# A change to a kernel

A Trainium2 kernel in raw Bass. Each change is traced through the code before it is run; then its result is given, and at the end why.

## The inputs

From the reference program:

~~~python
kernel_name = 'mk_pixart_seq_d2_seqx_r2_0ed7fa'
~~~

The reference program's inputs, by name, type and shape:

~~~text
x: float32 [8, 224, 512]
cond_1024: float32 [8, 512]
ctx_1024: float32 [8, 750, 512]
L0_xcond_ln1_w: float32 [1024, 512]
L0_xcond_ln1_b: float32 [1024]
L0_xcond_ln2_w: float32 [1024, 512]
L0_xcond_ln2_b: float32 [1024]
L0_xcond_ln3_w: float32 [1024, 512]
L0_xcond_ln3_b: float32 [1024]
L0_xcond_qkv_w: float32 [1536, 512]
L0_xcond_sa_out_w: float32 [512, 512]
L0_xcond_q_w: float32 [512, 512]
L0_xcond_k_w: float32 [512, 512]
L0_xcond_v_w: float32 [512, 512]
L0_xcond_ca_out_w: float32 [512, 512]
L0_xcond_ffn_w1: float32 [2048, 512]
L0_xcond_ffn_b1: float32 [2048]
L0_xcond_ffn_w2: float32 [512, 2048]
L0_xcond_ffn_b2: float32 [512]
L1_xcond_W_mod: float32 [512, 3072]
L1_xcond_b_mod: float32 [3072]
L1_xcond_W_qkv: float32 [512, 1536]
L1_xcond_b_qkv: float32 [1536]
L1_xcond_W_proj: float32 [512, 512]
L1_xcond_b_proj: float32 [512]
L1_xcond_W_qc: float32 [512, 512]
L1_xcond_b_qc: float32 [512]
L1_xcond_W_kvc: float32 [512, 1024]
L1_xcond_b_kvc: float32 [1024]
L1_xcond_W_cproj: float32 [512, 512]
L1_xcond_b_cproj: float32 [512]
L1_xcond_W_mlp1: float32 [512, 2048]
L1_xcond_b_mlp1: float32 [2048]
L1_xcond_W_mlp2: float32 [2048, 512]
L1_xcond_b_mlp2: float32 [512]
~~~

## The kernel

This version passes the check below. Parts that the changes do not touch are left out, as marked.

~~~python
from contextlib import ExitStack
import numpy as np
import concourse.bass as bass
from concourse import mybir
F32 = mybir.dt.float32
F32R = mybir.dt.float32r
BF16 = mybir.dt.bfloat16
ALU = mybir.AluOpType
ACT = mybir.ActivationFunctionType
AX = mybir.AxisListType
B, N, D = 8, 224, 512
NC = 750
H, HD = 16, 32
FF = 2048
P = 128
KT = D // P
TT, TP = 2, 112
HG = P // HD
NG = H // HG
SCALE = HD ** -0.5
STACK = 3 * HD
STACKM = STACK + 2
CHUNK = 1024
SWAP = [(i + HD // 2) % HD for i in range(HD)]
CREDIT = 16
class Tally:
    def __init__(self, sem):
        self.sem, self.base, self.per = sem, CREDIT, 0
    def at(self, rnd, n):
        rnd, ahead = rnd if isinstance(rnd, tuple) else (rnd, 0)
        return rnd * self.per + (self.base + ahead * self.per + n)
class Signals:
    def __init__(self, nc, ctx):
        def new(name):
            self.all[name] = Tally(ctx.enter_context(nc.semaphore(name)))
            return self.all[name]
        self.all = {}
        self.const = new("const")
        self.c_in = new("c_in")
        self.c_silu = new("c_silu")
        self.m_raw0 = new("m_raw0")
        self.m_raw1 = new("m_raw1")
        self.tr_full = new("tr_full")
        self.tr_free = new("tr_free")
        self.mod_rows = new("mod_rows")
        self.gates_out = new("gates_out")
        self.w_raw0 = new("w_raw0")
        self.w_raw1 = new("w_raw1")
        self.w_hi = new("w_hi")
        self.w_lo = new("w_lo")
        self.x_in = new("x_in")
# ... lines 52 to 61 stand in the diff
        self.ln_var = new("ln_var")
        self.rstd = new("rstd")
        self.xn_ready = new("xn_ready")
        self.cstats = new("cstats")
        self.cvar = new("cvar")
        self.crstd = new("crstd")
        self.cn_ready = new("cn_ready")
        self.ctx_full, self.ctx_free = new("ctx_full"), new("ctx_free")
        self.x_full, self.x_free = new("x_full"), new("x_free")
        self.f_full, self.f_free = new("f_full"), new("f_free")
        self.v_full, self.v_free = new("v_full"), new("v_free")
        self.y_full, self.y_free = new("y_full"), new("y_free")
        self.xm_ready = new("xm_ready")
        self.xm_hi = new("xm_hi")
        self.xm_lo = new("xm_lo")
        self.cx_hi = new("cx_hi")
        self.f_cos = new("f_cos")
        self.f_sin = new("f_sin")
        self.f_flat = new("f_flat")
        self.f_hi = new("f_hi")
        self.f_lo = new("f_lo")
        self.max_full = new("max_full")
        self.max_free = new("max_free")
        self.m_rows = new("m_rows")
        self.m_top = new("m_top")
        self.m_ready = new("m_ready")
        self.shift_full = new("shift_full")
        self.shift_free = new("shift_free")
        self.s_full = new("s_full")
# ... lines 91 to 116 left out
def f32(ap):
    return ap.bitcast(F32)
# ... lines 119 to 122 left out
def weight_chunks(w, hi, lo):
    rows, cols = w.shape
    wv = w.rearrange("(k p) n -> p k n", p=P)
    step = next(c for c in (CHUNK, 768, 512) if cols % c == 0)
    return [(wv[:, k, c:c + step], hi[:, k, c:c + step], lo[:, k, c:c + step])
            for k in range(rows // P) for c in range(0, cols, step)]
# ... lines 129 to 144 left out
def modulation(nc, s, t, io):
# ... lines 146 to 149 left out
    NV = len(chunks)
    with ExitStack() as ctx:
        def sb(name, shape, dt=F32):
            return ctx.enter_context(nc.sbuf_tensor(name, shape, dt))
        raw = sb("mod_raw", [P, 2, KT, D])
        cond = sb("cond", [P, 2, KT, B])
        rows = sb("mod_rows_sb", [B, NV, D])
        bias = sb("mod_bias", [B, NV, D])
        ps_rows = ctx.enter_context(nc.psum_tensor("ps_rows", [B, 2, D], F32))
        ps_vec = ctx.enter_context(nc.psum_tensor("ps_vec", [P, NV, KT, B], F32))
        s.plan(m_raw0=16 * NV // 2, m_raw1=16 * NV // 2, c_in=32 + 16 * 4, tr_full=NV, tr_free=NV, mod_rows=1,
             const=CONSTS, c_silu=1, gates_out=32)
        block = ctx.enter_context(nc.Block())
        @block.sync
        def _(sp):
# ... lines 165 to 177 left out
            for g, v in enumerate((8, 11)):
                sp.dma_start(io["gates"][g], rows[:, v, :]).then_inc(s.gates_out.sem, 8 * 2)
# ... lines 180 to 185 left out
        def _(pe):
# ... lines 187 to 198 left out
            for v in range(NV):
                for k in range(KT):
                    mm = pe.transpose(ps_vec[:, v, k, :], rows[:, v, k * P:(k + 1) * P], t.ident[0:B, 0:B])
            mm.then_inc(s.mod_rows.sem, 1)
        @block.vector
        def _(dve):
            dve.wait_ge(s.c_in.sem, s.c_in.at(0, 96))
            for i in range(NV):
                dve.wait_ge(s.tr_full.sem, s.tr_full.at(0, i + 1))
                dve.tensor_tensor(rows[:, i, :], ps_rows[:, i % 2, :], bias[:, i, :], ALU.add).then_inc(s.tr_free.sem, 1)
            dve.wait_ge(s.mod_rows.sem, s.mod_rows.at(0, 1))
            for ln, sc, sh in ((0, 0, 1), (1, 2, 3), (2, 4, 5), (3, 7, 6), (5, 10, 9)):
                dve.tensor_scalar(t.mod[:, ln, 0], ps_vec[:, sc], 1.0, None, ALU.add)
                dve.tensor_copy(t.mod[:, ln, 1], ps_vec[:, sh])
# ... lines 213 to 220 left out
def constants(pool, s, t):
    pool.memset(t.ident[:], 0.0).then_inc(s.const.sem, 1)
    pool.wait_ge(s.const.sem, s.const.at(0, 1))
    pool.affine_select(out=t.ident[:], in_=t.ident[:], compare_op=ALU.not_equal, fill=1.0, base=0,
# ... lines 225 to 251 left out
class Attention:
    def __init__(self, cross, layer):
        self.cross, self.layer = cross, layer
        self.keys = NC if cross else N
# ... lines 256 to 258 left out
        self.kcols = [(0, 376), (376, 750)] if cross else [(0, N)]
        self.fu = len(self.kcols) + 1
        self.mu = HG * (4 if cross else 1)
        self.gs = 1 if cross else 2
        self.fills = NG // self.gs // 2
        self.rope = layer == 0
        self.per_kind = dict(ctx=8 * cross, x=2, f=NG * self.fu, v=self.tiles, y=TT)
        body = [w for g in range(NG) for w in self.step(g)] + [(0, ("y", i)) for i in range(TT)]
        self.prologue = self.ring(self.prepare(), [None, None])
        self.rest = self.tail
        before = [(db - 1, e) for db, e in [w for w in body if w[1][0] in self.per_kind][-2:]]
        self.body = self.ring(body, before)
        self.last = self.ring([w for w in body if w[0] == 0], before)
    def nth(self, e):
        return e[1] * self.fu + e[2] if e[0] == "f" else e[1]
    def ring(self, events, before):
        used, out = list(before), []
        for db, e in events:
            if e[0] in self.per_kind:
                if e[0] not in ("f", "v") or e[-1] == 0:
                    used.append((db, e))
                out.append((db, e, len(used) % 2, used[-3]))
            else:
                out.append((db, e, None, None))
        self.tail = used[-2:]
        assert len(used) % 2 == 0
        return out
    def f(self, g, u):
        return [("f", g, u, k) for k in range(KT)]
    def v(self, *tiles):
        return [("v", i, k) for i in tiles for k in range(KT)]
    def prepare(self):
        m = [("m", 0, u) for u in range(self.mu)]
        half = self.mu // 2
        out = [("cln",)] * self.cross + [("ctx", i) for i in range(8 if self.cross else 0)]
        out += [("ln",)] + [("x", i) for i in range(2)]
        def group(g):
            fs = [self.f(g, u) for u in range(self.fu)]
            hs = [[("h", g, u)] for u in range(self.fu)]
            if self.cross:
# ... lines 299 to 305 stand in the diff
    def step(self, g):
        def mark(events, ahead=0):
            return [(ahead, e) for e in events]
        def weave(main, fill):
            out, n = [], 0
            for i, e in enumerate(main):
                out.append(e)
                while n < len(fill) * (i + 1) // len(main):
                    out.append(fill[n])
                    n += 1
            return out
        mg, md = (g + 1) % NG, (g + 1) // NG
        m = mark([("m", mg, u) for u in range(self.mu)], md)
        t0 = mark([("t", mg, 0)], md)
        t1 = mark([("t", g, 1)])
        s = [mark([("s", g, c, j) for j in range(HG)]) for c in range(self.pairs)]
        e = mark([("e", g, c) for c in range(self.pairs)])
        v = mark([("a", g, c) for c in range(self.pairs)])
        o, d = mark([("o", g)]), mark([("d", g)])
        if not self.cross:
            x = mark([("x", 0), ("x", 1)], 1)
            fh = [mark(self.f(i, 0) + self.f(i, 1), 1) for i in range(NG)]
            h = [mark([("h", i, 0), ("h", i, 1)], 1) for i in range(NG)]
            main = s[0][:2] + t1 + s[0][2:3] + m[:1] + s[0][3:] + m[1:2]
            tail = m[2:] + t0 + e + v + o + d
            if g == 0:
                return main + m[2:] + mark([("ln",)], 1) + t0 + e + v + x + weave(o + d, fh[0][:4]) + fh[0][4:] + h[0]
            if g == 1:
                return weave(main, fh[1]) + h[1] + tail
# ... lines 335 to 357 stand in the diff
    biased = layer == 1
    pre = "c" if cross else "s"
    with ExitStack() as ctx:
        def sb(name, shape, dt=F32):
            return ctx.enter_context(nc.sbuf_tensor(f"{pre}{layer}_{name}", shape, dt))
        def psum(name, shape):
            return ctx.enter_context(nc.psum_tensor(f"{pre}{layer}_ps_{name}", shape, F32))
        names = dict(k="wk", q="wq", v="wv", o="wo")
        W = {}
        if cross:
            srcs = {n: io[f"{'c' if cross else 's'}{layer}_{n}"] for n in ("wk", "wv", "wq", "wo")}
            for n in srcs:
                W[n] = (sb(n + "_hi", [P, KT, D], F32R), sb(n + "_lo", [P, KT, D], F32R))
            chunks = [c for n in ("wk", "wv", "wq", "wo") for c in weight_chunks(srcs[n], *W[n])]
        else:
            wq = (sb("qkv_hi", [P, KT, 3 * D], F32R), sb("qkv_lo", [P, KT, 3 * D], F32R))
            W["wq"], W["wk"], W["wv"] = [tuple(h[:, :, i * D:(i + 1) * D] for h in wq) for i in range(3)]
            W["wo"] = (sb("wo_hi", [P, KT, D], F32R), sb("wo_lo", [P, KT, D], F32R))
            chunks = weight_chunks(io[f"s{layer}_qkv"], *wq) + weight_chunks(io[f"s{layer}_wo"], *W["wo"])
        craw_all = sb("craw", [P, 6, D]) if cross else None
        stage = craw_all[:, 0:4].rearrange("p (s a) n -> p s (a n)", s=2) if cross else sb("stage", [P, 2, CHUNK])
        xa = sb("xa", [TP, TT, D])
        res = sb("res", [TP, TT, D])
        stt, mv, rs = sb("st", [P, 8, 6]), sb("mv", [P, 8, 2]), sb("rs", [P, 2, 8])
        xm = sb("xm", [P, 2, N])
        xh, xl = sb("xh", [P, KT, N], F32R), sb("xl", [P, KT, N], F32R)
        if cross:
# ... lines 385 to 394 stand in the diff
        kvh, kvl = (ch, cl) if cross else (xh, xl)
        wid = 376 if cross else N
        fa, fs = sb("fa", [P, 2, wid]), sb("fs", [P, 2, wid]) if a.rope else None
        if a.rope:
            cos, sin = sb("cos", [P, a.keys]), sb("sin", [P, a.keys])
        vt = sb("vt", [a.kp, a.tiles, D])
        mx, mhl = sb("mx", [TP, HG, TT]), sb("mhl", [TP, HG, TT, 2], BF16)
        mx2 = sb("mx2", [TP, HG, TT, 2]) if cross else None
        pt = sb("pt", [a.kp, 2, HG, 2, N])
        es = sb("es", [a.kp, HG, N])
        rec, af = sb("rec", [P, N]), sb("af", [P, N])
        ah, al = sb("ah", [P, NG, N], F32R), sb("al", [P, NG, N], F32R)
        if biased:
            ym = sb("ym", [TP, D])
            bq, bk = sb("bq", [P, KT]), sb("bk", [P, KT])
            bv, bo = sb("bv", [P, D]), sb("bo", [P, D])
            gate = sb("gate", [TP, D]) if not cross else None
        wk = psum("wk", [P, 2, 512])
        ps_max = psum("max", [P, 2, 512])
        ps_s = psum("s", [P, 2, 512])
        ps_o = psum("o", [P, 512])
# ... lines 416 to 426 stand in the diff
            per = 2 * a.pairs - 1
            return g * per + (2 * c - 1 if c > 0 else 0)
        def sum_pair(eng, b, g, c):
            cs = g * a.pairs + c
            eng.wait_ge(s.s_free.sem, s.s_free.at(b, (cs + 1) * HG))
            tile = [pt[:, cs % 2, :, k, :] for k in range(2)]
            if c == 0:
                eng.wait_ge(s.sum_done.sem, s.sum_done.at(b, g))
                eng.tensor_tensor(es[:], tile[0], tile[1], ALU.add).then_inc(s.e_sum.sem, 1)
            else:
                for k in range(2):
                    eng.wait_ge(s.e_sum.sem, s.e_sum.at(b, e_count(cs) + k))
                    eng.tensor_tensor(es[:], es[:], tile[k], ALU.add).then_inc(s.e_sum.sem, 1)
        def f_width(u):
            return a.kcols[u][1] - a.kcols[u][0] if u < len(a.kcols) else N
        def f_dst(g, u, half):
# ... lines 443 to 457 stand in the diff
             av_done=NG * a.pairs, sum_done=NG, stats=TT, ln_var=TT, rstd=2, xn_ready=TT,
             cstats=6 * cn, cvar=6 * cn, crstd=2 * cn, cn_ready=6 * cn,
             xm_ready=KT // 2, xm_hi=KT, xm_lo=KT, cx_hi=8 * cross,
             f_cos=nf * a.rope, f_sin=nf * a.rope, f_flat=nf * a.rope, f_hi=nf, f_lo=nf,
             m_top=2 * NG, m_ready=2 * NG, m_rows=2 * NG * cross, e_sum=NG * (2 * a.pairs - 1),
             a_rec=NG, a_flat=NG, a_hi=NG, a_lo=NG, y_mid=TT * biased, y_gate=TT * gated,
             c_in=16 * 6, const=2)
        full = dict(ctx=s.ctx_full, x=s.x_full, f=s.f_full, v=s.v_full, y=s.y_full)
        free = dict(ctx=s.ctx_free, x=s.x_free, f=s.f_free, v=s.v_free, y=s.y_free)
        block = ctx.enter_context(nc.Block())
        xv = x_src.rearrange("b (t p) d -> b p t d", p=TP)
        yv = x_dst.rearrange("b (t p) d -> b p t d", p=TP)
        @block.sync
        def _(sp):
            n = 0
            if a.rope:
                sp.dma_start(cos[:], io["cos"][:, 0:a.keys]).then_inc(s.c_in.sem, 16)
                sp.dma_start(sin[:], io["sin"][:, 0:a.keys]).then_inc(s.c_in.sem, 16)
                n += 2
            if biased:
                for dst, name in ((bq, "bq"), (bk, "bk")):
                    sp.dma_start(dst[:], io[f"{pre}_{name}"]).then_inc(s.c_in.sem, 16)
                for dst, name in ((bv, "bv"), (bo, "bo")):
                    sp.dma_start(dst[:], io[f"{pre}_{name}"].partition_broadcast(P)).then_inc(s.c_in.sem, 16)
                n += 4
            while n < 6:
                sp.dma_start(stt[:, 0, 0:2], io["cos"][:, 0:2]).then_inc(s.c_in.sem, 16)
                n += 1
                sp.wait_ge(s.c_in.sem, s.c_in.at(0, 16 * n))
            weights_sync(sp, s, chunks, stage)
            sp.wait_ge(s.w_lo.sem, s.w_lo.at(0, nchunks))
            def load(r, at):
                sp.wait_ge(s.x_full.sem, s.x_full.at(r, 0))
                sp.dma_start(xa[:], xv[at]).then_inc(s.x_in.sem, 16)
                if cross:
                    sp.wait_ge(s.ctx_full.sem, s.ctx_full.at(r, 0))
                    sp.dma_start(craw[:], io["ctx"][at].rearrange("(t p) d -> p t d", p=125)).then_inc(s.ctx_in.sem, 16)
            def refill(r, i):
                if cross:
                    done = s.s_full.at(r, (i - 1) * HG * a.pairs)
# ... lines 498 to 521 stand in the diff
                            to = slice(HD * row, HD * (row + 1))
                            sp.dma_start(f32(st2[to, i, :, j].rearrange("p a g n -> p a (g n)")),
                                         f32(src[own, i, kind].rearrange("p a g n -> p a (g n)"))).then_inc(sem, 16)
            def batch(b, more):
                if more:
                    load((b, 1), b + 1)
                if gated:
                    sp.wait_ge(s.y_gate.sem, s.y_gate.at(b, 0))
                    sp.dma_start(gate[:], io["gates"][0, b].partition_broadcast(TP)).then_inc(s.gate_in.sem, 16)
                sp.wait_ge(s.x_out.sem, s.x_out.at(b, 0))
                sp.dma_start(res[:], xv[b]).then_inc(s.res_in.sem, 16)
                if cross:
                    refill(b, 2)
                    refill(b, 3)
                if more:
                    refill((b, 1), 0)
                    refill((b, 1), 1)
                sp.wait_ge(s.y_free.sem, s.y_free.at(b, TT))
                sp.dma_start(yv[b], res[:]).then_inc(s.x_out.sem, 16)
            load(0, 0)
            refill(0, 0)
            refill(0, 1)
            with sp.Fori(0, B - 1) as b:
                batch(b, True)
            batch(B - 1, False)
            sp.wait_ge(s.x_out.sem, s.x_out.at(B, 0))
        @block.tensor
        def _(pe):
            pe.wait_ge(s.w_lo.sem, s.w_lo.at(0, nchunks))
            pe.wait_ge(s.const.sem, s.const.at(0, 2))
            def batch(b, events):
                def scores(r, g, c, j):
                    i = (g * a.pairs + c) * HG + j
                    if c == 0 and j in (0, 2):
                        pe.wait_ge(s.shift_free.sem, s.shift_free.at(r, 2 * g + j // 2 + 1))
                    pe.wait_ge(s.s_free.sem, s.s_free.at(r, i - 1))
                    for k in range(2):
                        kt = 2 * c + k
                        mm = pe.matmul(ps_s[0:a.kp, i % 2, k * N:(k + 1) * N],
                                       kstack(g, j, STACKM, kt * a.kp, (kt + 1) * a.kp),
                                       qstack(g, j, STACKM, 0, N), start=True, stop=True)
                    mm.then_inc(s.s_full.sem, 1)
                def values(r, g, c):
                    i = g * a.pairs + c
                    if c == 0:
                        pe.wait_ge(s.a_flat.sem, s.a_flat.at(r, g))
                    pe.wait_ge(s.s_free.sem, s.s_free.at(r, (i + 1) * HG))
                    for k in range(2):
                        for j in range(HG):
                            kt = 2 * c + k
                            h = g * HG + j
                            mm = pe.matmul(ps_o[HD * j:HD * (j + 1), 0:N], vt[:, kt, HD * h:HD * (h + 1)],
                                           pt[:, i % 2, j, k, :], start=(kt == 0), stop=(kt == a.tiles - 1))
                    mm.then_inc(s.av_done.sem, 1)
                def sums(r, g):
                    pe.wait_ge(s.e_sum.sem, s.e_sum.at(r, (g + 1) * (2 * a.pairs - 1)))
                    for j in range(HG):
                        mm = pe.matmul(ps_o[HD * j:HD * (j + 1), N:2 * N], t.ones[0:a.kp, 0:HD], es[:, j, :],
                                       start=True, stop=True)
                    mm.then_inc(s.sum_done.sem, 1)
                def maxima(r, g, u):
# ... lines 583 to 591 stand in the diff
                        mm = pe.matmul(ps_max[0:TP, i % 2, 0:376], qstack(g, j, STACK, q * TP, (q + 1) * TP),
                                       kstack(g, j, STACK, c0, c0 + 376), start=True, stop=True)
                    else:
                        for q in range(TT):
                            mm = pe.matmul(ps_max[0:TP, i % 2, q * N:(q + 1) * N],
                                           qstack(g, u, STACK, q * TP, (q + 1) * TP),
                                           kstack(g, u, STACK, 0, N), start=True, stop=True)
                    mm.then_inc(s.max_full.sem, 1)
                def shifts(r, g, half):
                    pe.wait_ge(s.m_ready.sem, s.m_ready.at(r, 2 * g + half + 1))
                    pe.wait_ge(s.shift_free.sem, s.shift_free.at(r, 2 * g + half))
                    for j in (2 * half, 2 * half + 1):
                        for q in range(TT):
                            c0 = (j % 2) * N + q * TP
                            mm = pe.matmul(ps_shift[STACK:STACKM, c0:c0 + TP], mhl[:, j, q, :],
                                           t.ident_bf[0:TP, 0:TP], start=True, stop=True)
                    mm.then_inc(s.shift_full.sem, 1)
                for db, e, bank, user in events:
                    kind, r = e[0], (b, db)
                    if user is not None and (kind not in ("f", "v") or e[-1] == 0):
                        db0, e0 = user
                        pe.wait_ge(free[e0[0]].sem, free[e0[0]].at((b, db0), a.nth(e0) + 1))
                    to = wk[:, bank, :] if bank is not None else None
                    if kind == "ctx":
                        k, half = e[1] // 2, e[1] % 2
                        if e[1] == 0:
                            pe.wait_ge(s.cn_ready.sem, s.cn_ready.at(r, 6)) if biased else pe.wait_ge(s.ctx_in.sem, s.ctx_in.at(r, 16))
                        for i in range(3):
                            mm = pe.transpose(to[:, i * 125:(i + 1) * 125], craw[:, 3 * half + i, k * P:(k + 1) * P],
                                              t.ident[0:125, 0:125])
                        mm.then_inc(s.ctx_full.sem, 1)
                    elif kind == "x":
                        if e[1] == 0:
                            pe.wait_ge(s.xn_ready.sem, s.xn_ready.at(r, TT))
                        for k in range(2):
                            for i in range(TT):
                                c0 = k * N + i * TP
                                kk = 2 * e[1] + k
                                mm = pe.transpose(to[:, c0:c0 + TP], xa[:, i, kk * P:(kk + 1) * P],
                                                  t.ident[0:TP, 0:TP])
                        mm.then_inc(s.x_full.sem, 1)
                    elif kind == "f":
                        _, g, u, k = e
                        isq = u == a.fu - 1
                        if k == 0 and (isq or not cross):
# ... lines 637 to 639 left out
                        wh, wl = W["wq" if isq else "wk"]
                        c0, c1 = (0, N) if isq else a.kcols[u]
                        sh, sl = (xh, xl) if isq else (kvh, kvl)
                        c = slice(g * P, (g + 1) * P)
                        mm = three_passes(pe, to[:, 0:c1 - c0], wh[:, k, c], wl[:, k, c],
                                          sh[:, k, c0:c1], sl[:, k, c0:c1], k == 0, k == KT - 1)
                        if k == KT - 1:
                            mm.then_inc(s.f_full.sem, 1)
                    elif kind == "v":
# ... lines 649 to 652 left out
                        c = slice(i * a.kp, (i + 1) * a.kp)
                        mm = three_passes(pe, to[0:a.kp, :], kvh[:, k, c], kvl[:, k, c],
                                          wh[:, k, :], wl[:, k, :], k == 0, k == KT - 1)
                        if k == KT - 1:
                            mm.then_inc(s.v_full.sem, 1)
                    elif kind == "y":
                        i = e[1]
                        pe.wait_ge(s.a_lo.sem, s.a_lo.at(r, NG))
                        wh, wl = W["wo"]
                        for k in range(KT):
                            c = slice(i * TP, (i + 1) * TP)
                            mm = three_passes(pe, to[0:TP, :], ah[:, k, c], al[:, k, c],
                                              wh[:, k, :], wl[:, k, :], k == 0, k == KT - 1)
                        mm.then_inc(s.y_full.sem, 1)
                    elif kind == "s":
                        scores(r, *e[1:])
                    elif kind == "a":
                        if e[1] == 0:
                            pe.wait_ge(s.v_free.sem, s.v_free.at(r, 2 * e[2] + 2))
                        values(r, e[1], e[2])
                    elif kind == "m":
                        maxima(r, e[1], e[2])
                    elif kind == "t":
                        shifts(r, e[1], e[2])
                    elif kind == "o":
                        sums(r, e[1])
            batch(0, a.prologue)
            for db, e in a.rest:
                pe.wait_ge(free[e[0]].sem, free[e[0]].at(0, a.nth(e) + 1))
            with pe.Fori(0, B - 1) as b:
                batch(b, a.body)
# ... lines 684 to 690 stand in the diff
            dve.wait_ge(s.c_in.sem, s.c_in.at(0, 96))
            def batch(b, events):
                for db, e, bank, user in events:
                    kind, r = e[0], (b, db)
                    if bank is not None and (kind not in ("f", "v") or e[-1] == KT - 1):
                        dve.wait_ge(full[kind].sem, full[kind].at(r, a.nth(e) + 1))
                        fr = wk[:, bank, :]
                    if kind == "cln" and biased:
                        dve.wait_ge(s.ctx_in.sem, s.ctx_in.at(r, 16))
                        ln_vector_stats(dve, s, r, craw, cst, cmv, 6, t.pad, s.cstats, s.cvar)
                        ln_vector_apply(dve, s, r, craw, cmv, crs, 6, s.crstd, s.cn_ready)
                    elif kind == "ln":
                        dve.wait_ge(s.x_in.sem, s.x_in.at(r, 16))
                        ln_vector_stats(dve, s, r, xa, stt[0:TP], mv[0:TP], TT, t.pad, s.stats, s.ln_var)
                        ln_vector_apply(dve, s, r, xa, mv[0:TP], rs[0:TP, :, 0:TT], TT, s.rstd, s.xn_ready)
                    elif kind == "ctx":
                        k, half = e[1] // 2, e[1] % 2
                        c = slice(375 * half, 375 * half + 375)
                        dve.wait_ge(s.cx_hi.sem, s.cx_hi.at(r, e[1] + 1))
                        dve.tensor_tensor(cl[:, k, c], fr[:, 0:375], f32(ch[:, k, c]), ALU.subtract).then_inc(s.ctx_free.sem, 1)
                    elif kind == "x":
                        for kk in range(2):
                            k = 2 * e[1] + kk
                            dve.wait_ge(s.xm_lo.sem, s.xm_lo.at(r, k - 1))
                            dve.tensor_scalar(xm[:, k % 2, :], fr[:, kk * N:(kk + 1) * N],
                                                   t.mod[:, ln, 0, k, bass.ds(b + db, 1)], t.mod[:, ln, 1, k, bass.ds(b + db, 1)],
                                                   ALU.mult, ALU.add).then_inc((s.xm_ready, s.x_free)[kk].sem, 1)
                    elif kind == "f" and e[-1] == KT - 1:
                        _, g, u, _ = e
                        n = a.nth(e)
                        isq = u == a.fu - 1
                        w = f_width(u)
                        c0 = 0 if isq else a.kcols[u][0]
                        dve.wait_ge(s.f_lo.sem, s.f_lo.at(r, n - 1))
                        if a.rope:
                            dve.tensor_tensor(fa[:, n % 2, 0:w], fr[:, 0:w], cos[:, c0:c0 + w], ALU.mult).then_inc(s.f_cos.sem, 1)
                            dve.stream_shuffle(fs[:, n % 2, 0:w], fr[:, 0:w], SWAP).then_inc(s.f_free.sem, 1)
                        else:
                            bias = (bq if isq else bk)[:, g:g + 1]
# ... lines 730 to 738 left out
                    elif kind == "m":
# ... lines 740 to 742 left out
                        half, nth = 2 * u // a.mu, 2 * g + 2 * u // a.mu
# ... lines 744 to 747 left out
                        else:
                            dve.tensor_reduce(mx[:, u, :], ps_max[0:TP, i % 2, 0:2 * N].rearrange("p (a n) -> p a n", a=2),
                                              AX.X, ALU.max).then_inc(s.max_free.sem, 1)
                        if last:
                            hs = slice(2 * half, 2 * half + 2)
# ... lines 753 to 762 left out
                    elif kind == "o":
# ... lines 764 to 766 left out
                        dve.reciprocal(rec[:], ps_o[:, N:2 * N]).then_inc(s.a_rec.sem, 1)
                        dve.wait_ge(s.a_rec.sem, s.a_rec.at(r, g + 1))
                        dve.tensor_tensor(af[:], ps_o[:, 0:N], rec[:], ALU.mult).then_inc(s.a_flat.sem, 1)
# ... lines 770 to 784 left out
                        dve.tensor_tensor(res[:, i, :], res[:, i, :], y, ALU.add).then_inc(s.y_free.sem, 1)
            batch(0, a.prologue)
            with dve.Fori(0, B - 1) as b:
                batch(b, a.body)
            batch(B - 1, a.last)
        @block.scalar
        def _(act):
            weights_scalar(act, s, chunks, stage)
            def batch(b, events):
                for db, e, bank, user in events:
                    kind, r = e[0], (b, db)
                    if kind == "ctx":
                        k, half = e[1] // 2, e[1] % 2
                        c = slice(375 * half, 375 * half + 375)
                        act.wait_ge(s.ctx_full.sem, s.ctx_full.at(r, e[1] + 1))
                        if e[1] == 0:
                            act.wait_ge(s.f_full.sem, s.f_full.at(r, 0))
                            act.wait_ge(s.v_full.sem, s.v_full.at(r, 0))
                        act.activation(ch[:, k, c], wk[:, bank, 0:375], ACT.Copy).then_inc(s.cx_hi.sem, 1)
                    elif kind == "x":
                        for kk in range(2):
                            k = 2 * e[1] + kk
                            if kk == 0:
                                act.wait_ge(s.xm_ready.sem, s.xm_ready.at(r, e[1] + 1))
                            else:
                                act.wait_ge(s.x_free.sem, s.x_free.at(r, e[1] + 1))
                            act.activation(xh[:, k, :], xm[:, k % 2, :], ACT.Copy).then_inc(s.xm_hi.sem, 1)
                    elif kind == "h":
# ... lines 813 to 830 stand in the diff
                    elif kind == "s":
                        _, g, c, j = e
                        cs = g * a.pairs + c
                        i = cs * HG + j
                        act.wait_ge(s.s_full.sem, s.s_full.at(r, i + 1))
                        if j == 0:
                            act.wait_ge(s.av_done.sem, s.av_done.at(r, cs - 1))
                            act.wait_ge(s.e_sum.sem, s.e_sum.at(r, e_count(cs - 1)))
                        act.activation(pt[:, cs % 2, j, :, :],
                                       ps_s[0:a.kp, i % 2, 0:2 * N].rearrange("p (a n) -> p a n", a=2),
                                       ACT.Exp, scale=SCALE).then_inc(s.s_free.sem, 1)
                    elif kind == "d":
                        g = e[1]
                        act.wait_ge(s.a_flat.sem, s.a_flat.at(r, g + 1))
                        act.activation(ah[:, g, :], af[:], ACT.Copy).then_inc(s.a_hi.sem, 1)
            batch(0, a.prologue)
            with act.Fori(0, B - 1) as b:
                batch(b, a.body)
            batch(B - 1, a.last)
        @block.gpsimd
        def _(pool):
            def batch(b, events):
                for db, e, bank, user in events:
                    kind, r = e[0], (b, db)
                    if kind == "cln" and biased:
                        ln_pool_rstd(pool, s, r, cmv, crs, t.eps[0:125, 1, 0:6], t.neghalf[0:125, 0:6], 6, s.cvar, s.crstd)
                    elif kind == "ln":
                        ln_pool_rstd(pool, s, r, mv[0:TP, 0:TT], rs[0:TP, :, 0:TT], t.eps[0:TP, layer, 0:TT],
# ... lines 859 to 864 left out
                    elif kind == "f" and a.rope and e[-1] == KT - 1:
# ... lines 866 to 868 left out
                        c0 = 0 if u == a.fu - 1 else a.kcols[u][0]
                        pool.wait_ge(s.f_free.sem, s.f_free.at(r, n + 1))
                        pool.tensor_tensor(fs[:, n % 2, 0:w], fs[:, n % 2, 0:w], sin[:, c0:c0 + w], ALU.mult).then_inc(s.f_sin.sem, 1)
# ... lines 872 to 889 left out
def feed_forward(nc, s, t, io, layer, x_src, x_dst):
    ln = 3 * layer + 2
    PB = 2
    T4 = PB * TT
    M = PB * N
# ... lines 895 to 898 left out
    with ExitStack() as ctx:
        def sb(name, shape, dt=F32):
            return ctx.enter_context(nc.sbuf_tensor(f"f{layer}_{name}", shape, dt))
# ... lines 902 to 915 left out
        ps_u = ctx.enter_context(nc.psum_tensor(f"f{layer}_u", [P, 3, 512], F32))
        ps_t = ctx.enter_context(nc.psum_tensor(f"f{layer}_t", [P, 512], F32))
        ps_y = ctx.enter_context(nc.psum_tensor(f"f{layer}_y", [P, T4, 512], F32))
        R = B // PB
        s.plan(**weights_plan(chunks), c_in=32, x_in=16, res_in=16, gate_in=16 * PB * gated, x_out=16,
# ... lines 921 to 924 left out
        block = ctx.enter_context(nc.Block())
        @block.sync
        def _(sp):
# ... lines 928 to 930 left out
            with sp.Fori(0, R) as r:
# ... lines 932 to 937 left out
                sp.wait_ge(s.x_out.sem, s.x_out.at(r, 0))
                sp.dma_start(res[:], xv[r]).then_inc(s.res_in.sem, 16)
                sp.wait_ge(s.y_ready.sem, s.y_ready.at(r, T4))
                sp.dma_start(yv[r], res[:]).then_inc(s.x_out.sem, 16)
            sp.wait_ge(s.x_out.sem, s.x_out.at(R, 0))
        @block.tensor
        def _(pe):
            pe.wait_ge(s.w_lo.sem, s.w_lo.at(0, len(chunks)))
            with pe.Fori(0, R) as r:
# ... lines 947 to 953 left out
                def up(f):
                    pe.wait_ge(s.g_flat.sem, s.g_flat.at(r, f - 2))
                    for k in range(KT):
                        c = slice(f * P, (f + 1) * P)
# ... lines 958 to 960 left out
                def down(f):
# ... lines 962 to 964 left out
                    for i in range(T4):
                        c = slice(i * TP, (i + 1) * TP)
# ... lines 967 to 978 left out
        def _(dve):
            weights_vector(dve, s, chunks, stage)
            dve.wait_ge(s.c_in.sem, s.c_in.at(0, 32))
            with dve.Fori(0, R) as r:
# ... lines 983 to 985 left out
                for k in range(KT):
                    dve.wait_ge(s.tr_full.sem, s.tr_full.at(r, k + 1))
                    dve.wait_ge(s.xm_lo.sem, s.xm_lo.at(r, k - 1))
                    for i in range(PB):
                        c = slice(i * N, (i + 1) * N)
                        dve.tensor_scalar(xm[:, k % 2, c], ps_t[:, c], t.mod[:, ln, 0, k, bass.ds(r * PB + i, 1)],
                                          t.mod[:, ln, 1, k, bass.ds(r * PB + i, 1)], ALU.mult, ALU.add).then_inc((s.xm_ready, s.tr_free)[i].sem, 1)
# ... lines 993 to 1034 left out
class Tables:
    def __init__(self, nc, ctx):
        def sb(name, shape, dt=F32):
            return ctx.enter_context(nc.sbuf_tensor(name, shape, dt))
        self.ident = sb("ident", [P, P])
        self.ident_bf = sb("ident_bf", [P, P], BF16)
        self.ones = sb("ones", [P, HD])
# ... lines 1042 to 1045 left out
def build(nc, io):
    with ExitStack() as ctx:
        s = Signals(nc, ctx)
        t = Tables(nc, ctx)
# ... lines 1050 to 1061 left out
def rope_tables():
    half = HD // 2
    inv = (np.float32(1.0) / np.float32(10000.0) ** (np.arange(half, dtype=np.float32) / np.float32(half))).astype(np.float32)
    ang = (np.arange(NC, dtype=np.float32)[:, None] * inv[None, :]).astype(np.float32)
    c, s = np.cos(ang).T.astype(np.float32), np.sin(ang).T.astype(np.float32)
    return np.tile(np.concatenate([c, c]), (HG, 1)), np.tile(np.concatenate([-s, s]), (HG, 1))
def kernel(**inputs):
# ... lines 1069 to 1074 left out
    arrays = dict(
        x=g["x"], ctx=g["ctx_1024"], condT=g["cond_1024"].T, cos=cos, sin=sin,
# ... lines 1077 to 1092 left out
    io["out"] = nc.dram_tensor("out", (B, N, D), F32, kind="ExternalOutput").ap()
    for k in ("x1", "x2", "x3"):
        io[k] = nc.dram_tensor(k, (B, N, D), F32, kind="Internal").ap()
# ... lines 1096 to 1099 left out
~~~

## The check

Each version is built for the chip and then run in the instruction-level simulator with its race detector on. The run must end, and the outputs must be finite and agree with the reference within bounds. A version can fail by a data race, a semaphore race, a deadlock, NaN or inf, wrong values, a read of memory that it has not written, or a refusal by the build. The simulator fills memory that was never written with NaN and refuses most reads of bytes that still belong to an earlier tile.

## Change 1, to the kernel above

~~~diff
--- before.py
+++ after.py
@@ -52,10 +52,8 @@
         self.res_in = new("res_in")
         self.ctx_in = new("ctx_in")
         self.gate_in = new("gate_in")
-        self.k_in0 = new("k_in0")
-        self.k_in1 = new("k_in1")
-        self.q_in0 = new("q_in0")
-        self.q_in1 = new("q_in1")
+        self.fill0 = new("fill0")
+        self.fill1 = new("fill1")
         self.x_out = new("x_out")
         self.two_waits = new("two_waits")
         self.stats = new("stats")
@@ -299,7 +297,7 @@
                 return fs[0] + fs[1] + hs[0] + hs[1] + fs[2] + hs[2]
             return fs[0] + fs[1] + hs[0] + hs[1]
         if self.cross:
-            out += group(0) + self.v(0, 1, 2) + group(1) + self.v(3, 4, 5)
+            out += group(0) + self.v(0, 1, 2) + group(1) + self.v(3, 4, 5) + self.f(2, 0) + self.f(2, 1)
         else:
             out += group(0) + group(1) + self.v(0, 1) + group(2) + group(3)
         return [(0, e) for e in out + m[:half] + [("t", 0, 0)] + m[half:]]
@@ -335,23 +333,27 @@
             if g == 2:
                 return weave(main, fh[2]) + h[2] + tail
             return weave(main, fh[3]) + h[3] + m[2:] + t0 + e + v + o + mark(self.v(0), 1) + d + mark(self.v(1), 1)
+        kg, kd = (g + 3) % NG, (g + 3) // NG
         fg, fd = (g + 2) % NG, (g + 2) // NG
-        f = [mark(self.f(fg, u), fd) for u in range(3)]
+        fk = mark(self.f(kg, 0) + self.f(kg, 1), kd)
+        fq = mark(self.f(fg, 2), fd)
         h = [mark([("h", fg, u)], fd) for u in range(3)]
         late = mark([("o", g - 1)]) if g else []
         later = mark([("d", g - 1)]) if g else []
-        scores = weave(s[0][:2] + t1 + late + s[0][2:] + later + s[1] + e[:1] + v[:1] + s[2] + e[1:2] + v[1:2], f[0] + f[1][:2])
+        scores = s[0][:2] + t1 + s[0][2:] + h[0] + late + s[1][:2] + h[1] + s[1][2:] + fq[:2] + later
+        scores += weave(s[2], e[:1] + fq[2:] + v[:1]) + h[2] + e[1:2]
+        ctx = mark([("ctx", i) for i in range(8)], 1)
+        x = mark([("ln",), ("x", 0), ("x", 1)], 1)
+        if g == 1:
+            scores += weave(m[:4], ctx)
+            return scores + v[1:2] + m[4:5] + v[2:] + m[5:8] + x + t0 + weave(m[8:14], fk) + m[14:] + e[2:]
+        scores += v[1:2] + weave(m[:3], fk[:3]) + v[2:] + weave(m[3:8], fk[3:5]) + t0
+        if g == 0:
+            return scores + mark([("cln",)], 1) + weave(m[8:14], fk[5:]) + m[14:] + e[2:]
         if g == 3:
-            maxima = weave(m[:3], f[1][2:]) + h[0] + h[1] + m[3:4] + v[2:] + weave(m[4:8], f[2]) + t0 + h[2]
             vs = mark(self.v(*range(6)), 1)
-            return scores + maxima + weave(m[8:], vs[:12]) + e[2:] + vs[12:18] + o + vs[18:20] + d + vs[20:]
-        maxima = weave(m[:3], f[1][2:]) + h[0] + h[1] + m[3:4] + v[2:] + weave(m[4:8], f[2]) + t0
-        maxima += m[8:10] + h[2]
-        if g == 0:
-            maxima += mark([("cln",)], 1)
-        if g == 1:
-            return scores + maxima + weave(m[10:], mark([("ln",)] + [("ctx", i) for i in range(8)] + [("x", 0), ("x", 1)], 1)) + e[2:]
-        return scores + maxima + m[10:] + e[2:]
+            return scores + weave(m[8:11], fk[5:]) + weave(m[11:], vs[:8]) + e[2:] + vs[8:16] + o + vs[16:20] + d + vs[20:]
+        return scores + weave(m[8:14], fk[5:]) + m[14:] + e[2:]
 def attention_phase(nc, s, t, io, cross, layer, x_src, x_dst):
     a = Attention(cross, layer)
     ln = 3 * layer + int(cross)
@@ -385,10 +387,8 @@
             craw = craw_all[0:125]
             cst, cmv, crs = sb("cst", [125, 6, 6]), sb("cmv", [125, 6, 2]), sb("crs", [125, 2, 6])
             ch, cl = sb("ch", [P, KT, NC], F32R), sb("cl", [P, KT, NC], F32R)
-            ksrc = sb("ksrc", [P, 2, NC], F32R)
-            qsrc = sb("qsrc", [P, 2, N], F32R)
-            kst = sb("kst", [P, 2, HG, NC], F32R)
-            qst = sb("qst", [P, 2, HG, N], F32R)
+            src = sb("src", [P, 2, NC + N], F32R)
+            stk = sb("stk", [P, 2, HG, NC + N], F32R)
         else:
             src = sb("src", [P, 2, 4, 2, N], F32R)
             st2 = sb("st2", [P, 2, 2, HG, 2, N], F32R)
@@ -416,11 +416,11 @@
         ps_shift = psum("shift", [P, 512])
         def kstack(g, j, rows, c0, c1):
             if cross:
-                return kst[0:rows, g % 2, j, c0:c1]
+                return stk[0:rows, g % 2, j, c0:c1]
             return st2[0:rows, g // 2, 0, j, g % 2, c0:c1]
         def qstack(g, j, rows, c0, c1):
             if cross:
-                return qst[0:rows, g % 2, j, c0:c1]
+                return stk[0:rows, g % 2, j, NC + c0:NC + c1]
             return st2[0:rows, g // 2, 1, j, g % 2, c0:c1]
         def e_count(cs):
             g, c = divmod(cs, a.pairs)
@@ -443,15 +443,15 @@
             isq = u == a.fu - 1
             if not cross:
                 return src[:, g // 2, 2 * isq + half, g % 2, :]
-            return qsrc[:, half, :] if isq else ksrc[:, half, a.kcols[u][0]:a.kcols[u][1]]
+            return src[:, half, NC:] if isq else src[:, 1 - half, a.kcols[u][0]:a.kcols[u][1]]
         slots = 2
-        dmas = 12
+        dmas = 16 if cross else 12
         nchunks = len(chunks)
         nf = NG * a.fu
         gated = biased and not cross
         cn = biased and cross
         s.plan(**weights_plan(chunks), x_in=16, res_in=16, ctx_in=16 * cross, gate_in=16 * gated,
-             k_in0=16 * dmas * a.fills, k_in1=16 * dmas * a.fills, q_in0=16 * dmas * a.fills * cross, q_in1=16 * dmas * a.fills * cross, x_out=16,
+             fill0=16 * dmas * a.fills, fill1=16 * dmas * a.fills, x_out=16,
              ctx_full=a.per_kind["ctx"], ctx_free=a.per_kind["ctx"], x_full=2, x_free=2,
              f_full=nf, f_free=nf, v_full=a.tiles, v_free=a.tiles, y_full=TT, y_free=TT, max_full=NG * a.mu, max_free=NG * a.mu,
              s_full=NG * HG * a.pairs, s_free=NG * HG * a.pairs, shift_full=NG * 2, shift_free=NG * 2,
@@ -498,24 +498,20 @@
                     sp.wait_ge(s.f_lo.sem, s.f_lo.at(r, a.nth(("f", i, 1)) + 1))
                     sp.sem_inc(s.two_waits.sem, 1)
                     sp.wait_ge(s.s_full.sem, done)
-                    sem = (s.k_in0, s.k_in1)[i % 2].sem
+                    sem = (s.fill0, s.fill1)[i % 2].sem
+                    rows = [slice(HD * j, HD * (j + 1)) for j in range(HG)]
                     for j in range(HG):
-                        own = slice(HD * j, HD * (j + 1))
-                        for row, kh in ((0, 0), (1, 0), (2, 1)):
-                            to = slice(HD * row, HD * (row + 1))
-                            sp.dma_start(f32(kst[to, i % 2, j, :]), f32(ksrc[own, kh, :])).then_inc(sem, 16)
+                        sp.dma_start(f32(stk[0:HD, i % 2, j, 0:NC]), f32(src[rows[j], 1, 0:NC])).then_inc(sem, 16)
                     sp.wait_ge(s.f_lo.sem, s.f_lo.at(r, a.nth(("f", i, 2)) + 1))
-                    sem = (s.q_in0, s.q_in1)[i % 2].sem
                     for j in range(HG):
-                        own = slice(HD * j, HD * (j + 1))
-                        for row, qh in ((0, 0), (1, 1), (2, 0)):
-                            to = slice(HD * row, HD * (row + 1))
-                            sp.dma_start(f32(qst[to, i % 2, j, :]), f32(qsrc[own, qh, :])).then_inc(sem, 16)
+                        sp.dma_start(f32(stk[HD:2 * HD, i % 2, j, :]), f32(src[rows[j], 1, :])).then_inc(sem, 16)
+                        sp.dma_start(f32(stk[2 * HD:STACK, i % 2, j, :]), f32(src[rows[j], 0, :])).then_inc(sem, 16)
+                        sp.dma_start(f32(stk[0:HD, i % 2, j, NC:]), f32(src[rows[j], 0, NC:])).then_inc(sem, 16)
                 else:
                     sp.wait_ge(s.f_lo.sem, s.f_lo.at(r, a.nth(("f", 2 * i + 1, 1)) + 1))
                     sp.sem_inc(s.two_waits.sem, 1)
                     sp.wait_ge(s.s_full.sem, s.s_full.at(r, (2 * i - 2) * HG * a.pairs))
-                    sem = (s.k_in0, s.k_in1)[i].sem
+                    sem = (s.fill0, s.fill1)[i].sem
                     for j in range(HG):
                         own = slice(HD * j, HD * (j + 1))
                         for row, kind in ((0, slice(0, 4, 2)), (1, slice(0, 4, 3)), (2, slice(1, 3, 1))):
@@ -583,9 +579,7 @@
                     i = g * a.mu + u
                     slot, fill = (g % 2, g // 2 + 1) if cross else (g // 2, 1)
                     if u == 0:
-                        pe.wait_ge((s.k_in0, s.k_in1)[slot].sem, (s.k_in0, s.k_in1)[slot].at(r, 16 * dmas * fill))
-                        if cross:
-                            pe.wait_ge((s.q_in0, s.q_in1)[slot].sem, (s.q_in0, s.q_in1)[slot].at(r, 16 * dmas * fill))
+                        pe.wait_ge((s.fill0, s.fill1)[slot].sem, (s.fill0, s.fill1)[slot].at(r, 16 * dmas * fill))
                     pe.wait_ge(s.max_free.sem, s.max_free.at(r, i - 1))
                     if cross:
                         j, q, c0 = u // 4, u // 2 % 2, (0, NC - 376)[u % 2]
@@ -684,7 +678,7 @@
             batch(B - 1, a.last)
         @block.vector
         def _(dve):
-            stack = kst[STACK:STACKM].rearrange("p a h n -> p (a h n)") if cross else \
+            stack = stk[STACK:STACKM].rearrange("p a h n -> p (a h n)") if cross else \
                 st2[STACK:STACKM, :, 0].rearrange("p a h g n -> p a (h g n)")
             dve.memset(f32(stack), -1.0).then_inc(s.const.sem, 2)
             weights_vector(dve, s, chunks, stage)
@@ -813,18 +807,18 @@
                         _, g, u = e
                         n = a.nth(("f", g, u))
                         if cross:
-                            if u != 1:
+                            if u == 0:
                                 prev = g - 1 if g else 3
-                                filled = ((s.k_in0, s.k_in1), None, (s.q_in0, s.q_in1))[u][prev % 2]
+                                filled = (s.fill0, s.fill1)[prev % 2]
                                 act.wait_ge(filled.sem, filled.at(r, 16 * dmas * (prev // 2 + 1) - (0 if g else 16 * dmas * a.fills)))
                         elif g % 2 == 0 and u == 0:
-                            act.wait_ge((s.k_in0, s.k_in1)[g // 2].sem, (s.k_in0, s.k_in1)[g // 2].at(r, 0))
+                            act.wait_ge((s.fill0, s.fill1)[g // 2].sem, (s.fill0, s.fill1)[g // 2].at(r, 0))
                         act.wait_ge(s.f_flat.sem, s.f_flat.at(r, n + 1)) if a.rope else act.wait_ge(s.f_free.sem, s.f_free.at(r, n + 1))
                         act.activation(f_dst(g, u, 0), fa[:, n % 2, 0:f_width(u)], ACT.Copy).then_inc(s.f_hi.sem, 1)
                     elif kind == "t":
                         _, g, half = e
                         act.wait_ge(s.shift_full.sem, s.shift_full.at(r, 2 * g + half + 1))
-                        q = qst[STACK:STACKM, g % 2, 2 * half:2 * half + 2, :] if cross else \
+                        q = stk[STACK:STACKM, g % 2, 2 * half:2 * half + 2, NC:] if cross else \
                             st2[STACK:STACKM, g // 2, 1, 2 * half:2 * half + 2, g % 2, :]
                         act.activation(q, ps_shift[STACK:STACKM, 0:2 * N].rearrange("p (a n) -> p a n", a=2),
                                        ACT.Copy).then_inc(s.shift_free.sem, 1)
~~~

### Trace

1. Hunks in order.
 - Signals: `k_in0/k_in1/q_in0/q_in1` become `fill0/fill1`.
 - `prepare`, cross: `self.f(2, 0) + self.f(2, 1)` join the prologue (`wk` banks, `fa` slots).
 - `step`, cross: K projections move one group ahead (`kg`), Q stays at `fg`; the order of s, e, a, h, ctx, x, m, t, o, d events is rewritten.
 - Buffers: `ksrc`/`qsrc` become `src [P, 2, NC+N]`, `kst`/`qst` become `stk [P, 2, HG, NC+N]`.
 - `kstack`/`qstack`: columns 0:NC and NC: of `stk`.
 - `f_dst`, `dmas` (16 when cross), plan entries for `fill0/1`.
 - `refill`: 4 DMAs after K, 12 after Q, one semaphore.
 - PE `maxima`: one fill wait. DVE memset now over `stk`. ACT `h`: fill wait at u == 0 only; ACT `t` writes `stk[..., NC:]`.

2. Space and names. Per partition, `ksrc`+`qsrc` was 2·750+2·224 = 1948 words; `src` is 2·974 = 1948. `kst`+`qst` was 2·4·750+2·4·224 = 7792; `stk` is 2·4·974 = 7792. Nothing grows. The printed uses of the four old semaphore names are all replaced.

3. Do the stacked rows still multiply correctly? `src[:, 1 - half, ...]` puts K hi in src[:,1] and K lo in src[:,0]; `src[:, half, NC:]` puts Q hi in src[:,0] and Q lo in src[:,1]. Stack rows 0:32 receive K hi (`src[rows[j], 1, 0:NC]`) and Q hi (`src[rows[j], 0, NC:]`). Rows 32:64 receive src[:,1]: K hi and Q lo. Rows 64:96 receive src[:,0]: K lo and Q hi. The sum is hi·hi + hi·lo + lo·hi, as with the old pairs (0,0), (0,1), (1,0). Every row below 96 is covered in both column ranges by 4 + 12 = 16 DMAs, which matches `dmas = 16`.

4. Rows 96:98: the DVE memset of -1 covers all of `stk`, Q columns included; ACT `t` then overwrites `NC:`. PE waits for `s.const.at(0, 2)` before any matmul, and `t` waits on `shift_full` from PE, so the memset comes first. The fills touch only rows 0:96. No overlap is found.

5. Can one fill semaphore be met by two fills? A fill adds 16·16 = 256; per batch `a.fills` = 2, hence 512. PE waits for 256 for group 0 and 512 for group 2. `refill(b, 2)` first waits on `s_full` for all of group 0's 12 scores, which PE issues after its fill wait for group 0. Fill 2 therefore cannot count toward fill 0's wait. ACT's `h(1,0)` waits on fill0 too, and `f_lo` for (2,1), needed by the next fill on it, comes after that `h`. Each wait is for a full fill, as the Trainium skill's DMA page asks: only the full increment means that the data has landed.

6. Does `h` overwrite `src` while a fill reads it? `if u == 0` waits for the whole previous fill, Q included; u = 1 and 2 follow on ACT's queue, behind the blocking wait. For g = 0, prev = 3 and the count is 512 − 512 = 0 of the next round, meaning all of this batch's fills on fill1. The hi write is closed; the lo write's line is left out.

7. Bank ring. Prologue users: 2 placeholders + 8 ctx + 2 x + 6 f + 6 v + 2 new f = 26, even. Body: 2 + 12 f + 6 v + 8 ctx + 2 x + 2 y = 32, even. `last`: 2 + f(2,2), f(3,0), f(3,1), f(3,2) + 2 y = 8, even. The assertion holds. No other `wk` user falls between the k parts of one f: `fk[:3]`, `fk[3:5]`, `fk[5:]` stay contiguous among the users. `fa` slot for n = 6 needs `f_lo` ≥ 5 and for n = 7 ≥ 6; `h(1,2)` is already in the prologue, so both are met.

8. Now the new score order in step g = 0, batch 0. The six key tiles make three pairs (c = 0, 1, 2; `kt = 2 * c + k`, `stop=(kt == a.tiles - 1)`, with `self.v(0..5)`). The list is `s[0][:2] + t1 + s[0][2:] + h[0] + late + s[1][:2] + h[1] + s[1][2:] + fq[:2] + later`, then `weave(s[2], e[:1] + fq[2:] + v[:1]) + h[2] + e[1:2]`.
 `fq` has KT = 4 parts, so `fq[2:]` has 2 and the fill has 1 + 2 + 1 = 4 items; main has 4. The weave threshold is 4·(i+1)//4 = i+1, so one fill item follows each main item: s(2,0), e(0), s(2,1), fq2, s(2,2), fq3, s(2,3), a(0). Here s(2,j) is ("s", 0, 2, j) and a(0) is ("a", 0, 0). Thus the first values event stands behind all four scores of c = 2. Before the change, `v[:1]` stood in front of `s[2]`.

9. Does ACT need a(0) before it can release those scores? For c = 2, cs = 2 and j = 0 ACT executes `act.wait_ge(s.av_done.sem, s.av_done.at(r, cs - 1))`, that is, one av_done in this round. It protects `pt[:, cs % 2]`, slot 0, which pair 0 wrote and a(0) reads. The only increment is `mm.then_inc(s.av_done.sem, 1)` in `values`. The prologue holds no "a" event, so no values event has run when batch 0's body begins.

10. Does PE reach a(0) without that release? Scores use two `ps_s` banks: `pe.wait_ge(s.s_free.sem, s.s_free.at(r, i - 1))`. For s(2,0), i = 8 needs 7 exps; i = 9 needs 8. Exps 0 to 7 (c = 0 and c = 1) can all finish: for cs = 1 the wait is av_done ≥ 0, and for cs = 0 it is ≥ −1, both met by the credit. So i = 8 and 9 issue. Then fq2 runs. s(2,2), i = 10, needs s_free ≥ 9, the exp of i = 8. That exp is s(2,0)'s, and ACT is held at av_done ≥ 1.

11. Could the credit open this? `at` returns `rnd * per + (base + n)`, with `base` starting at `CREDIT`. For n = 1 in round 0 that is base + 1. The credit is what lets negative counts pass; if the semaphores started higher than the base, n = 1 would protect nothing anywhere. The setup lines are left out, but the scheme leaves a(0) as the source of the first count.

12. Could another engine or a reordering break the cycle? The e(0) sum needs only s_free ≥ 4 and `e_sum` counts, and it finishes; the wait that remains on ACT is av_done. PE's waits sit on its own instruction stream, and the Trainium skill states for TensorE that matmuls start and complete in program order, only weight loads being pulled ahead. So a(0)'s matmuls cannot pass s(2,2) and s(2,3). PE waits for ACT's exp of i = 8, ACT waits for PE's a(0), and neither moves. The cycle does not depend on timing.

13. The remaining order, briefly. `ctx` in step 1 comes after f(3,2), and its ACT waits for `f_full` and `v_full` of the finished round hold; x follows f(3,2) on PE as well. The fill chain refill(b,2), refill(b,3), refill((b,1),0) asks only for earlier steps' `f_lo` and scores. No second fault is found there.

14. Weighing: the stack layout, fill counts and ring parity close. The certain fault is the placement of `v[:1]` at the end of the weave with `s[2]`, met in the first body step of each cross phase, with no finished output before it. The forecast is that instructions wait on each other for ever: PE at `s_free` for score 10, ACT at `av_done` for pair 2.

Verdict before the run: it deadlocks (chance of passing: 3 in 100).

### Result

The version deadlocked.

~~~text
DeadlockException: Deadlock detected!
simulate(): machine quiescent with 18 timeline(s) still parked — deadlock:
  Core 0: PE waits for ACT, ACT waits for PE.
  The program has branches, so an instruction said to be still to come may never run.
  Core 0: PE is stuck at I-3109 (Matmult, kernel.py:556): s_free (Sem156) is 152 and must be >= 153. ACT I-5841 (Activation, kernel.py:833) adds 1 on each pass of its loop, and ACT is stuck in that loop at I-5902; 223 more instructions would add to it.
  Core 0: ACT is stuck at I
~~~

## Trying a fix

Steps 8 to 10 found this cycle. PE's `s_free` at 152, needing 153, is eight exps against nine, the wait before score i = 10. ACT's own line is cut. The repair must issue `v[:1]` before the third score of `s[2]`, since both `ps_s` banks are then taken.

~~~diff
--- before.py
+++ after.py
@@ -342,5 +342,5 @@
         later = mark([("d", g - 1)]) if g else []
         scores = s[0][:2] + t1 + s[0][2:] + h[0] + late + s[1][:2] + h[1] + s[1][2:] + fq[:2] + later
-        scores += weave(s[2], e[:1] + fq[2:] + v[:1]) + h[2] + e[1:2]
+        scores += weave(s[2], e[:1] + v[:1] + fq[2:]) + h[2] + e[1:2]
         ctx = mark([("ctx", i) for i in range(8)], 1)
         x = mark([("ln",), ("x", 0), ("x", 1)], 1)
~~~

PE now meets s(2,0), s(2,1), a(0), s(2,2). The first two need seven and eight exps, and a(0) needs four, so `av_done` releases the ninth exp. The sum e(0) still precedes the last Q part. Ring order and all counts stay the same, and every group shares this line. The remaining risk is a race or a wait that the early deadlock hid in later steps, where left-out lines handle the low parts; the printed order shows none. Chance of passing: 85 in 100.

The patched version passed the check.

The run confirms that moving `v[:1]` ahead of the third score of `s[2]` removes the cycle, and no second fault shows behind it; the patched version was not run on a chip. The patch cures the fault and adds no wait. It gives up only the place of one values event: both remaining Q parts still lie in the weave, and the rest of the reordering stays. No other printed place needs mending.

## Why change 1 failed

The rule comes from the two slots of `pt[:, cs % 2]`: before its first exp, pair `cs` needs pair `cs - 2` consumed. Before the change, `v[:1] + s[2]` kept that order inside the older weave, because `weave` never reorders its main list. Once `v[:1]` became a fill, its place depended on list lengths. A chip would hang too: the cycle lies in the kernel's own waits and per-engine order. No chip run is given.

The trace in hindsight. Steps 8 to 10 decided it.

Step 12 is false in a detail: "The e(0) sum needs only s_free ≥ 4 and `e_sum` counts". For c == 0 the second wait is `s.sum_done.at(b, g)`, which is count 0 for group 0 and already met; the `e_sum` wait is in the other branch. The cycle is unaffected.

Step 11 rested on left-out setup lines for the starting credit; the deadlock message settles that doubt. Step 6 left the lo write open at a left-out line; the check of the patched version reported no race there. Step 13 found no second fault, and the patched version, which keeps the rest of the reordering, passed.

To carry over. When a reordering of per-engine event lists moves a consumer behind later producers, count the buffer slots: here, with two `pt` slots and two `ps_s` banks, the values of pair 0 must stand before the third score of pair 2.
